# A change to a kernel

A Trainium2 kernel in raw Bass. Each change is traced through the code before it is run; then its result is given, and at the end why.

## The inputs

From the reference program:

~~~python
kernel_name = 'mk_xattn_ffn_d1_seqx_r2_35db0b'
~~~

The reference program's inputs, by name, type and shape:

~~~text
x: float32 [8, 1024, 512]
ctx_1024: float32 [8, 64, 512]
L0_xattn_ln_l_w: float32 [512]
L0_xattn_ln_l_b: float32 [512]
L0_xattn_ln_c_w: float32 [512]
L0_xattn_ln_c_b: float32 [512]
L0_xattn_Wq: float32 [512, 1024]
L0_xattn_Wkv: float32 [512, 2048]
L0_xattn_Wo: float32 [1024, 512]
L0_xattn_bo: float32 [512]
L0_ffn_clip_x: float32 [1]
L0_ffn_clip_down: float32 [1]
L0_ffn_w_gate: float32 [1408, 512]
L0_ffn_w_up: float32 [1408, 512]
L0_ffn_w_down: float32 [512, 1408]
~~~

## The kernel

This version passes the check below. Parts that the changes do not touch are left out, as marked.

~~~python
import numpy as np
import concourse.bass as bass
import concourse.mybir as mybir
from contextlib import ExitStack
fp32 = mybir.dt.float32
fp16 = mybir.dt.float16
bf16 = mybir.dt.bfloat16
i32 = mybir.dt.int32
ALU = mybir.AluOpType
ACT = mybir.ActivationFunctionType
AX = mybir.AxisListType
P = 128
NB, NTOK, D = 8, 1024, 512
SEQ, H, DH = 64, 16, 64
INNER = H * DH
FF = 1408
GT = 512
NG = NB * NTOK // GT
TT = GT // P
DC = D // P
IC = INNER // P
KT = 8
KS = SEQ // KT
FT = FF // P
NCTX = NB * SEQ
EPS = 1e-5
CLIP = 11.0
QMAX = 127.0
MAGIC = 1.5 * 2.0 ** 23
# ... lines 30 to 42 left out
def rsqrt(nc, dve, y, v, t, sem, base):
    k = [0]
    def done(ins):
# ... lines 46 to 49 left out
    for _ in range(3):
# ... lines 51 to 58 left out
class Counter:
    def __init__(self, eng, sem):
        self.eng, self.sem, self.n = eng, sem, 0
    def __call__(self, ins):
        self.n += 1
        ins.then_inc(self.sem, 1)
        self.eng.wait_ge(self.sem, self.n)
class Kept:
    pass
def attention(nc, ctx, sem, keep, vectors, ctx_in, wq, wkv, wo, x_in, w_gate, w_up, w_down, kv_d, fold_d, x1_d, gate_up_q, down_q):
    sb = lambda n, s, d: ctx.enter_context(nc.sbuf_tensor(n, s, d))
# ... lines 70 to 93 left out
    magic = keep.magic
# ... lines 95 to 117 left out
    reach = sb("amax_all", [P, 8], fp32)
    SL, SB, SC, WK, WQ, WV, WO = 0, 1, 2, 4, 5, 6, 7
# ... lines 120 to 134 left out
    const_turned, step, sig = sem("const_turned"), sem("open_step"), sem("clip_exp")
# ... lines 136 to 147 left out
    ln_step, ln_y, y_hi, y_lo = sem("ln_step"), sem("ln_y"), sem("y_hi"), sem("y_lo")
# ... lines 149 to 151 left out
    prob, prob_hi, prob_lo = sem("prob"), sem("prob_hi"), sem("prob_lo")
    x_biased, x_scaled = sem("x_biased"), sem("x_scaled")
    outs, outs_taken, x1_step, x1_seen = sem("outs"), sem("outs_taken"), sem("x1_step"), sem("x1_seen")
# ... lines 155 to 158 left out
    keep.done = dict(magic_set=magic_set, scores=scores, m_psum=m_psum, v_psum=v_psum, f_spilled=f_spilled, x1_stored=x1_stored, x1_seen=x1_seen)
# ... lines 160 to 173 left out
    def wait(eng, s, v):
        if v > 0:
            eng.wait_ge(s, v)
# ... lines 177 to 196 left out
    def on_sync(sp):
# ... lines 198 to 229 left out
        def turn(g, t):
            sp.wait_ge(y_lo, 4 * g + t + 1)
            if t == 0:
                wait(sp, scores, 8 * (g - 1))
            sp.dma_start_transpose(yT[:, g % 2, :, :, t * P:(t + 1) * P].rearrange("p a c n -> p (a c) n"),
                                   y16[:, t % 2].rearrange("p a n -> p (a n)")).then_inc(y_turned[t % 2], 16)
        def spill_fold(b):
            for k in range(4):
                for a in range(2):
                    sp.wait_ge((v_hi, v_lo)[a], 8 * b + 2 * k + 2)
                    if k == 0 and a == 0:
                        wait(sp, fold_loaded, 32 * b)
                    sp.dma_start(fold_units[a, k], stage[:, k, a]).then_inc(fold_spilled[k], 16)
        def load_fold(b, s):
            wait(sp, outs, 4 * s)
# ... lines 245 to 248 left out
        def load_unit(u):
            wait(sp, f_rounded, u)
# ... lines 251 to 266 left out
        def store_x1(g):
            sp.wait_ge(x1_seen, g + 1)
# ... lines 269 to 284 left out
        for s in range(STEPS):
# ... lines 286 to 302 left out
            if s == NG - 1:
                keep.fetch(sp)
# ... lines 305 to 310 left out
    def on_gpsimd(pool):
        do = Counter(pool, made)
        do(nc.gpsimd.memset(keep.ident32[:], 0.0))
        do(nc.gpsimd.affine_select(out=keep.ident32[:], in_=keep.ident32[:], compare_op=ALU.not_equal, fill=1.0,
                                   base=0, pattern=[[-1, P]], channel_multiplier=1))
        nc.gpsimd.memset(magic[:, 0:1], MAGIC).then_inc(magic_set, 1)
        nc.gpsimd.memset(magic[:, 1:2], -MAGIC).then_inc(magic_set, 1)
        def bias(g, t):
            pool.wait_ge(ln_y, 4 * g + t + 1)
            nc.gpsimd.tensor_tensor(x[:, g % 4, t], x[:, g % 4, t], keep.bo[:], ALU.add).then_inc(x_biased, 1)
        def add_up(g, t):
            pool.wait_ge(exps, 8 * g + t + 1)
            if t == 1:
                wait(pool, sums_turned, g)
                nc.gpsimd.tensor_tensor(esum[:], E[:, g % 2, 0], E[:, g % 2, 1], ALU.add).then_inc(sums, 1)
            else:
                pool.wait_ge(sums, 7 * g + t - 1)
                nc.gpsimd.tensor_tensor(esum[:], esum[:], E[:, g % 2, t], ALU.add).then_inc(sums, 1)
# ... lines 329 to 331 left out
                nc.gpsimd.tensor_copy(cTv[:, a, c].rearrange("p (b s t) -> p b s t", b=NB, s=KS),
                                      cT[:, a, c].rearrange("p (b t s) -> p b s t", b=NB, s=KS)).then_inc(made, 1)
        pool.wait_ge(ld_misc, 48)
        for t in range(TT):
# ... lines 336 to 344 stand in the diff
                    bias(s + 1, t)
    def on_scalar(act):
        def high_y(g, t):
            act.wait_ge(ln_y, 4 * g + t + 1)
            wait(act, y_turned[t % 2], 32 * g + 16 * (t // 2))
            nc.scalar.activation(y16[:, t % 2, 0], y[:, t % 2], ACT.Copy).then_inc(y_hi, 1)
        def fold_key(b, u):
            act.wait_ge(m_psum, 8 * b + u + 1)
            nc.scalar.activation(M2[:, 0, u // 2, :, u % 2, :], ring[u % 4][:].rearrange("p (t u) -> p t u", t=KT),
                                 ACT.Copy, scale=mcol[:, u // 2:u // 2 + 1]).then_inc(m_hi, 1)
        def fold_value(b, q):
            act.wait_ge(v_psum, 8 * b + q + 1)
            if q == 0:
                wait(act, prob_lo, 16 * b)
            nc.scalar.activation(stage[:, q // 2, 0, q % 2], value_product(b, q)[:], ACT.Copy, scale=VALUE_GAIN).then_inc(v_hi, 1)
        def fold(s, u):
            if keys_folded_in(s) is not None:
                fold_key(keys_folded_in(s), u)
            elif values_folded_in(s) is not None:
                fold_value(values_folded_in(s), u)
        def cap(g, t):
            act.wait_ge(scores, 8 * g + t + 1)
            if g % 2 == 1:
                act.wait_ge(fold_spilled[t // 2], 32 * ((g - 1) // 2) + 32)
            else:
                wait(act, prob_lo, 8 * (g - 2) + t + 1)
            k = 8 * (g // 2) + t
            if t == 0 and g == 0:
                act.wait_ge(biases, 1)
            nc.scalar.activation(E[:, g % 2, t], ring[t % 4][:], ACT.Relu, scale=keep.score_scale[:],
                                 bias=keep.score_bias[:, k:k + 1]).then_inc(capped, 1)
        def floor(g, t):
            act.wait_ge(capped, 8 * g + t + 1)
            nc.scalar.activation(E[:, g % 2, t], E[:, g % 2, t], ACT.Relu, scale=-1.0, bias=keep.bounds[:, 0:1]).then_inc(floored, 1)
        def exp(g, t):
            act.wait_ge(floored, 8 * g + t + 1)
            nc.scalar.activation(E[:, g % 2, t], E[:, g % 2, t], ACT.Exp, bias=keep.bounds[:, 1:2]).then_inc(exps, 1)
        def high(g, t):
# ... lines 383 to 386 left out
            if g == NG - 1:
                act.wait_ge(scores, KT * NG)
            else:
                wait(act, outs, 4 * (g - 1) if t < PSLOTS - KT else 4 * g)
            nc.scalar.activation(probs(g, 0, t), E[:, g % 2, t], ACT.Copy).then_inc(prob_hi, 1)
        def rescale(g):
# ... lines 393 to 395 left out
            nc.scalar.activation(x[:, g % 4], x[:, g % 4], ACT.Copy, scale=keep.out_unscale[:]).then_inc(x_scaled, 1)
        def scale_unit(u):
            act.wait_ge(f_known, u + 1)
            for k in range(2) if u < FT else range(1):
                part = slice(k * D, (k + 1) * D) if u < FT else slice(0, FF)
                nc.scalar.activation(raw[:, part], raw[:, part], ACT.Identity, scale=inv[:, k:k + 1], bias=magic[:, 0:1]).then_inc(f_scaled, 1)
# ... lines 402 to 406 left out
        def weight_high(kind, c):
# ... lines 408 to 411 left out
            nc.scalar.activation(w16[kind][:, 0, c], (wk32, wv32)[kind][:, c], ACT.Copy,
                                 scale=sc[:, 0, (WK, WV)[kind]:(WK, WV)[kind] + 1]).then_inc(w_hi, 1)
# ... lines 414 to 416 left out
        def q_high(n):
# ... lines 418 to 420 left out
            nc.scalar.activation(keep.wqT16[:, 0, n, :], ring[n % 4][:], ACT.Copy, scale=sc[:, 0, WQ:WQ + 1]).then_inc(q_hi, 1)
        def wo_high(k):
            if k == 0:
                act.wait_ge(scales, 5)
            nc.scalar.activation(keep.wo16[:, 0, 2 * k:2 * k + 2], wo32[:, 2 * k:2 * k + 2], ACT.Copy, scale=sc[:, 0, WO:WO + 1]).then_inc(o_hi, 1)
        act.wait_ge(magic_set, 2)
        nc.scalar.activation(warm[:], magic[:, 0:1], ACT.Identity)
# ... lines 428 to 430 left out
        for c in range(DC):
            act.wait_ge(c_turned, c + 1)
            taken = nc.scalar.activation(cT[:, 0, c, :], ring[c][:], ACT.Identity, scale=ccol[:, 0, c:c + 1], bias=ccol[:, 1, c:c + 1])
            if c == 1:
                taken.then_inc(c_full, 1)
            else:
                nc.scalar.activation(cf[:, c], ring[c][:], ACT.Identity, scale=ccol[:, 0, c:c + 1], bias=ccol[:, 1, c:c + 1]).then_inc(c_full, 1)
# ... lines 438 to 456 left out
        nc.scalar.activation(keep.clips[:], keep.clips[:], ACT.Exp, scale=-1.0).then_inc(sig, 1)
# ... lines 458 to 468 left out
                rescale(0)
            if n >= 6:
                high_y(1, n - 6)
                wo_high(n - 6)
# ... lines 473 to 481 stand in the diff
                exp(s, t)
                if s == 0:
                    if t in (0, 2):
                        wo_high(2 + t // 2)
# ... lines 486 to 504 left out
        for t in range(2, KT):
            high(NG - 1, t)
    def on_vector(dve):
        ln = Counter(dve, ln_step)
        def norm_stats(g, tiles=range(TT)):
            dve.wait_ge(x_loaded[g % 4], 16 * (g // 4) + 16)
            wait(dve, ln_step, ln.n)
# ... lines 512 to 519 left out
        def norm_rstd(first, last):
            part = slice(norm_slot(first), norm_slot(last) + 1)
            dve.wait_ge(ln_step, ln.n)
            ln(nc.vector.tensor_scalar(rv[:, part], mv[:, part, :, 1], 1.0 + EPS, EPS * EPS, ALU.mult, ALU.add))
            rsqrt(nc, dve, rs[:, part], rv[:, part], rt[:, part], ln_step, ln.n)
            ln.n += RSQRT_OPS
            ln(nc.vector.tensor_scalar(rs[:, part], rs[:, part], LN_GAIN, None, ALU.mult))
        def norm_rows(g, t):
            wait(dve, y_lo, 4 * g + t - 1)
            j = norm_slot(g)
            nc.vector.tensor_scalar(y[:, t % 2], x[:, g % 4, t], mv[:, j, t, 0:1], rs[:, j, t:t + 1], ALU.subtract, ALU.mult).then_inc(ln_y, 1)
        def low_y(g, t):
            dve.wait_ge(y_hi, 4 * g + t + 1)
            nc.vector.tensor_tensor(y16[:, t % 2, 1], y[:, t % 2], y16[:, t % 2, 0], ALU.subtract).then_inc(y_lo, 1)
        def fold_key(b, u):
            dve.wait_ge(m_hi, 8 * b + u + 1)
            nc.vector.scalar_tensor_tensor(M2[:, 1, u // 2, :, u % 2, :], ring[u % 4][:].rearrange("p (t u) -> p t u", t=KT),
                                           mcol[:, u // 2:u // 2 + 1], M2[:, 0, u // 2, :, u % 2, :], ALU.mult, ALU.subtract).then_inc(m_lo, 1)
        def fold_value(b, q):
            dve.wait_ge(v_hi, 8 * b + q + 1)
            nc.vector.scalar_tensor_tensor(stage[:, q // 2, 1, q % 2], value_product(b, q)[:], VALUE_GAIN, stage[:, q // 2, 0, q % 2],
                                           ALU.mult, ALU.subtract).then_inc(v_lo, 1)
# ... lines 542 to 546 left out
        def invert(g):
# ... lines 548 to 550 left out
            nc.vector.tensor_reduce(dsum[:], esumT[:], AX.X, ALU.add).then_inc(dens, 1)
            dve.wait_ge(dens, g + 1)
            nc.vector.reciprocal(rsum[:], dsum[:]).then_inc(rdens, 1)
            dve.wait_ge(rdens, g + 1)
            wait(dve, prob, 8 * g)
            nc.vector.transpose(pd[:].rearrange("p (n s) -> p n s", s=KS),
                                rsum[:].rearrange("p (n a) -> p n a", a=1).broadcast_to((P, GT // KS, KS))).then_inc(rden_turned, 1)
# ... lines 558 to 562 left out
        def low(g, t):
            dve.wait_ge(prob_hi, 8 * g + t + 1)
            nc.vector.tensor_tensor(probs(g, 1, t), E[:, g % 2, t], probs(g, 0, t), ALU.subtract).then_inc(prob_lo, 1)
        def take_sum(g, t):
# ... lines 567 to 569 left out
            xt, row = x[:, g % 4, t], keep.rows[:, TT * g + t]
            nc.vector.tensor_tensor_reduce(xt, po[t % 2][:], xt, keep.out_scale[:], -3e38,
                                           ALU.add, ALU.max, row[:, 2:3]).then_inc(outs_taken, 1)
        def take_stats(g, t):
            xt, row = x[:, g % 4, t], keep.rows[:, TT * g + t]
            dve.wait_ge(outs_taken, 4 * g + t + 1)
            nc.vector.bn_stats(st1[:, t, :], xt).then_inc(x1_step, 1)
# ... lines 577 to 579 left out
            if t == TT - 1:
                ins.then_inc(x1_seen, 1)
            elif g == NG - 1:
                ins.then_inc(keep.row_known, 1)
# ... lines 584 to 586 left out
        def unit_range(u):
            dve.wait_ge(f_loaded, 16 * (2 * min(u + 1, FT) + max(u + 1 - FT, 0)))
            if u < FT:
                scale = keep.row_scale[:, :, :].rearrange("p w t -> p (w t)")[:, 2 * u:2 * u + 2]
                src = raw[:, 0:2 * D].rearrange("p (t d) -> p t d", t=2)
            else:
                scale, src = keep.down_scale[:, u - FT:u - FT + 1], raw[:]
# ... lines 594 to 605 left out
        do = Counter(dve, step)
# ... lines 607 to 685 left out
        def split_q_bias():
# ... lines 687 to 689 left out
            for h in range(2):
                rows = slice(64 * h, 64 * h + 64)
                own = [q_parts_flat[rows, a].rearrange("p (j z s) -> p j z s", j=2, s=KS)[:, :, 0:16:5, :] for a in range(2)]
                spread = qb[rows, :].rearrange("p (j i s) -> p j i s", j=2, s=1).broadcast_to((64, 2, 4, KS))
# ... lines 694 to 702 left out
        def score_biases():
# ... lines 704 to 707 left out
            nc.vector.tensor_scalar(keep.score_bias[:], keep.score_bias[:], tmp[:, 2:3], CLIP, ALU.mult, ALU.add).then_inc(biases, 1)
        def output_scales():
# ... lines 710 to 712 left out
            nc.vector.reciprocal(keep.out_unscale[:], keep.out_scale[:]).then_inc(out_known, 1)
# ... lines 714 to 722 left out
        for c in range(DC):
# ... lines 724 to 726 left out
            nc.vector.tensor_tensor(cT[:, 1, c, :], cf[:, c], cT[:, 0, c, :], ALU.subtract).then_inc(c_lo, 1)
# ... lines 728 to 752 left out
        for n in range(IC):
# ... lines 754 to 756 left out
            if n < 4:
                low_y(0, n)
# ... lines 759 to 775 left out
            if n == 7:
                low_y(1, 0)
                low_y(1, 1)
        for s in range(NG):
            more = s + 1 < NG
            for t in range(KT):
# ... lines 782 to 788 left out
                if s > 0 and t == (4 if s == 1 else 6):
                    low(s - 1, KT - 1)
                if s == 0:
# ... lines 792 to 795 left out
                    if t in (3, 5):
                        low_y(1, 2 + t // 4)
# ... lines 798 to 801 left out
                if s == 1:
                    if t in (2, 3):
                        norm_stats(2, (2 * t - 4, 2 * t - 3))
                    if t == 4:
                        norm_rows(2, 0)
                        norm_rows(2, 1)
# ... lines 808 to 815 stand in the diff
                if t < 2:
                    norm_stats(s + 1, (2 * t, 2 * t + 1))
                if t == 2:
                    norm_aggregates(s + 1)
                    norm_rstd(s + 1, s + 1)
                for k in LOW_BESIDE[t]:
                    low_y(s + 1, k)
                for k in NORM_BESIDE[t]:
                    norm_rows(s + 1, k)
            if s == 0:
                invert(0)
                continue
# ... lines 828 to 835 stand in the diff
                norm_rows(2, 3)
                low_y(2, 2)
                low_y(2, 3)
            if s <= UNITS:
# ... lines 840 to 852 left out
        last = NG - 1
        unit_range(last - 1)
        invert(last)
        take(last - 1, 0)
        for t in range(3):
            divide(last, t)
        low(last, 0)
        take(last - 1, 1)
        low(last, 1)
        for t in range(3, 5):
            divide(last, t)
            low(last, t - 1)
        take_sum(last - 1, 2)
        for t in range(5, KT):
            divide(last, t)
            low(last, t - 1)
# ... lines 869 to 891 stand in the diff
                pe.wait_ge(m_lo, 4 + t + 1)
            elif keys_folded_in(s - 1) is not None:
                pe.wait_ge(m_lo, 8 * keys_folded_in(s - 1) + 4 + t + 1)
            elif s > 1 and values_folded_in(s - 1) is not None:
# ... lines 896 to 911 left out
        def fold_keys(b, c):
# ... lines 913 to 918 left out
            elif b == 0:
# ... lines 920 to 923 left out
            w = slice(c * P, (c + 1) * P)
            for q in range(IC):
                for n, (i, j) in enumerate(SPLITS):
                    for h in range(2):
                        at = slice(64 * h, 64 * h + 64)
                        out = ring[(u + h) % 4][:].rearrange("p (t q s) -> p t q s", t=KT, q=IC)[:, :, q, :]
                        ins = nc.tensor.matmul(out, keep.wqT16[at, i, q, w],
                                               kb[at, j, q, :].rearrange("p (t s) -> p t s", t=KT),
# ... lines 932 to 934 left out
        def fold_values(b, k):
# ... lines 936 to 949 left out
            for n, (i, j) in enumerate(SPLITS):
                for h in range(2):
                    at = slice(64 * h, 64 * h + 64)
# ... lines 953 to 965 left out
        def output(g, t):
# ... lines 967 to 970 left out
            wait(pe, outs_taken, 4 * g + t - 1)
# ... lines 972 to 979 left out
            for k in range(KT):
                if t == 0:
                    pe.wait_ge(prob_lo, 8 * g + k + 1)
# ... lines 983 to 988 left out
        def run_in(count):
            half = keep.ident32[:].bitcast(bf16)
            for _ in range(count):
                nc.tensor.matmul(po[0][:, 0:2 * P], half[:, 0:P], half, start=True, stop=True)
# ... lines 993 to 995 left out
        def spread_rows(slot, to, count):
            pe.wait_ge(spread_in, count)
            nc.tensor.matmul(to, ones[:], diag[:, slot], start=True, stop=True).then_inc(spread_out, 1)
# ... lines 999 to 1027 left out
        def bias_product():
            pe.wait_ge(qb_split, 2)
            for i in range(4):
                for m, (a, b) in enumerate(SPLITS):
                    for h in range(2):
                        rows = slice(64 * h, 64 * h + 64)
# ... lines 1034 to 1048 left out
        nc.tensor.transpose(misc[:, 0:4 * DC], vec_rows, keep.ident32[0:4 * DC, 0:4 * DC]).then_inc(const_turned, 1)
# ... lines 1050 to 1087 left out
        for s in range(NG):
            more = s + 1 < NG
            for t in range(KT):
# ... lines 1091 to 1101 left out
def ffn(nc, ctx, sem, keep, gate_up_q, down_q, x1_d, h_d, out):
    sb = lambda n, s, d: ctx.enter_context(nc.sbuf_tensor(n, s, d))
    w = keep.w
    done = keep.done
    xa2 = sb("xa", [P, 2, TT, D], fp32)
    xq = sb("xq", [P, TT, D], bf16)
    xqT = sb("xqT", [P, 2, DC, GT], bf16)
    sg = sb("sg", [P, 4, GT], fp32)
    xa3 = sb("xa3", [P, 2, TT, D], fp32)
    gate_scale = sb("gate_scale", [P, FT], fp32)
    rowq, rtmp, rvar, far, one = keep.rowq, keep.rtmp, keep.rvar, keep.far, keep.one
    hscale = sb("hscale", [P, FT], fp32)
# ... lines 1114 to 1116 left out
    magic = keep.magic
    ones = sb("ones", [P, P], fp32)
    diag = sb("scale_diag", [P, DC, P], fp32)
    hb = sb("hb", [P, 5, FT, GT], fp32)
    hq = w[:, 0:2].rearrange("p j (i n) -> p j i n", n=GT)
# ... lines 1122 to 1129 stand in the diff
    w_turned = [sem(f"w_turned{k}") for k in range(3)]
    d_spread = sem("d_spread")
    step, range_in, range_all = sem("rows_step"), sem("range_in"), sem("range_all")
# ... lines 1133 to 1141 stand in the diff
    h_loaded = [sem(f"h_loaded{k}") for k in range(5)]
    r_loaded = [sem(f"r_loaded{k}") for k in range(5)]
    out_stored = [sem(f"out_stored{k}") for k in range(5)]
# ... lines 1145 to 1151 stand in the diff
    taken_as = lambda q: KEPT + q if q < 5 else q - 5
    h_slot = lambda q: HOME[KEPT + q % 5]
    BY_SCALAR = (FT - 2, FT)
    scaled_by = lambda q, m: (FT * q + m if q < 2 else 2 * FT + (FT + 2) * (q - 2) + m)
    THIRDS = ((0, 4), (4, 8), (8, FT))
# ... lines 1157 to 1160 left out
    sums_of = lambda q: pu if q % 2 == 0 else pg
    def wait(eng, s, v):
        if v > 0:
            eng.wait_ge(s, v)
    def fetch(sp):
        sp.wait_ge(done["f_spilled"], 16 * FT)
        sp.wait_ge(done["m_psum"], 8 * NB)
        sp.wait_ge(done["v_psum"], 8 * NB)
        for k in range(2):
            sp.dma_start_transpose((wg, wu)[k], gate_up_q[k * FF:(k + 1) * FF]).then_inc(w_turned[k], 16)
        sp.wait_ge(done["scores"], KT * NG)
# ... lines 1172 to 1206 stand in the diff
            sp.dma_start_transpose(wd, down_q).then_inc(w_turned[2], 16)
        def turn(g):
            sp.wait_ge(x_rounded, g)
            wait(sp, ups, FT * (g - 1))
            for t in range(TT):
                sp.dma_start_transpose(xqT[:, g % 2, :, t * P:(t + 1) * P], xq[:, t]).then_inc(x_turned[g % 2], 16)
# ... lines 1213 to 1216 left out
        def load_r(q):
            slot = r_slot(q)
            wait(sp, out_stored[slot], 16 * (q // 5))
            sp.dma_start(xa[slot], x1_d[taken_as(q)]).then_inc(r_loaded[slot], 16)
# ... lines 1221 to 1236 left out
        sp.wait_ge(ups, NG * FT)
# ... lines 1238 to 1241 left out
        for q in range(NG):
# ... lines 1243 to 1245 left out
            if q < NG - 1:
                sp.wait_ge(added, 2 * q + 2)
                sp.wait_ge(added_too, 2 * q + 2)
                sp.dma_start(og[taken_as(q)], xa[slot]).then_inc(out_stored[slot], 16)
            else:
                for t in range(TT):
                    if t < 2:
                        sp.wait_ge(added, 2 * q + t + 1)
                    else:
                        sp.wait_ge(added_too, 2 * q + t - 1)
                    sp.dma_start(og[taken_as(q)][:, t], xa[slot][:, t]).then_inc(out_stored[slot], 16)
            if 1 < q < NG - 3:
                load_r(q + 3)
# ... lines 1259 to 1286 stand in the diff
            slot = r_slot(q)
            pool.wait_ge(r_loaded[slot], 16 * (q // 5) + 16)
            for t in range(2):
                pool.wait_ge(down_taken, 4 * q + t + 1)
                nc.gpsimd.tensor_tensor(xa[slot][:, t], xa[slot][:, t], sg[:, t], ALU.add).then_inc(added, 1)
    def on_scalar(act):
        def silu(n):
            act.wait_ge(gates, n + 1)
# ... lines 1295 to 1308 stand in the diff
        act.wait_ge(down_scales, 1)
        for q in range(NG):
            slot = h_slot(q)
            if q >= 5:
                act.wait_ge(h_loaded[slot], 16 * len(THIRDS) * (q // 5))
            for m in range(FT):
                nc.scalar.activation(hb[:, slot, m], hb[:, slot, m], ACT.Identity, scale=hscale[:, m:m + 1], bias=magic[:, 0:1]).then_inc(h_scaled, 1)
            if q > 1:
                act.wait_ge(h_scaled, scaled_by(q, FT))
                wait(act, downs, 4 * (q - 1))
                for m in range(*BY_SCALAR):
                    nc.scalar.activation(hq[:, q % 2, m], hb[:, slot, m], ACT.Identity, bias=magic[:, 1:2]).then_inc(h_scaled, 1)
    def on_vector(dve):
# ... lines 1322 to 1362 stand in the diff
                dve.wait_ge(a_loaded[j], 16 * (g // 2) + 16)
                for t in range(TT):
                    k = 4 * g + t
                    nc.vector.tensor_scalar(xa[j][:, t], xa[j][:, t], rows[:, k:k + 1, 0], rowq[:, k:k + 1], ALU.subtract, ALU.mult).then_inc(x_step, 1)
            if part == 1:
                dve.wait_ge(x_step, TT + 5 * (g - 1) + 4)
                nc.vector.tensor_scalar(xa[j], xa[j], QMAX, -QMAX - 1.0, ALU.min, ALU.max).then_inc(x_step, 1)
            if part == 2:
                dve.wait_ge(x_step, TT + 5 * (g - 1) + 5)
                if g > 1:
                    dve.wait_ge(x_turned[1 - j], 64 * (g // 2))
                nc.vector.tensor_scalar(xq[:], xa[j], MAGIC, MAGIC, ALU.add, ALU.subtract).then_inc(x_rounded, 1)
        def hidden(g, i):
            n = FT * g + i
            dve.wait_ge(silus, n + 1)
            dve.wait_ge(ups, n + 1)
            nc.vector.tensor_tensor(hb[:, HOME[g], i], pu[n % 4][:], sg[:, n % 4], ALU.mult).then_inc(hs, 1)
        def reach(g, i):
            dve.wait_ge(hs, FT * g + i + 1)
            nc.vector.tensor_reduce(hmax_g[:, i:i + 1], hb[:, HOME[g], i], AX.X, ALU.max, apply_absolute_value=True).then_inc(reaches, 1)
        for slot in range(4):
            dve.wait_ge(done["x1_stored"][slot], 16 * NG // 4)
        for c in range(DC):
            nc.vector.tensor_scalar(diag[:, c], keep.ident32[:], keep.down_scale[:, c:c + 1], None, ALU.mult).then_inc(ones_set, 1)
        for g in range(NG):
            if HOME[g] < 2:
                wait(dve, h_stored[HOME[g]], 16 * stores_of(HOME[g], g))
            for i in range(FT):
                hidden(g, i)
                if i > 0:
                    reach(g, i - 1)
                if i in (1, 2, 3) and g + 1 < NG:
                    round_x(g + 1, i - 1)
            reach(g, FT - 1)
# ... lines 1397 to 1399 left out
        do_(nc.vector.tensor_tensor(hmax[:], hmax[:], hscale[:], ALU.mult))
        nc.vector.tensor_reduce(one[:, 1:2], hmax[:], AX.X, ALU.max).then_inc(range_in, 1)
        dve.wait_ge(range_all, 2)
        do_(nc.vector.tensor_tensor(one[:, 6:7], one[:, 5:6], keep.clips[:, 1:2], ALU.mult))
        do_(nc.vector.reciprocal(one[:, 7:8], one[:, 6:7]))
        nc.vector.tensor_scalar(hscale[:], hscale[:], one[:, 7:8], None, ALU.mult).then_inc(down_scales, 1)
        dve.wait_ge(d_spread, 1)
        do_(nc.vector.tensor_scalar(down[:], pg[0][:], one[:, 6:7], None, ALU.mult))
        def round_h(q, n):
            m0, m1 = parts(q)[n]
            by_scalar = q > 1 and m1 == FT
            last = BY_SCALAR[0] if by_scalar else m1
            dve.wait_ge(h_scaled, scaled_by(q, last))
            wait(dve, downs, 4 * (q - 1))
            nc.vector.tensor_scalar(hq[:, q % 2, m0:last], hb[:, h_slot(q), m0:last], MAGIC, QMAX, ALU.subtract, ALU.min).then_inc(h_step, 1)
# ... lines 1415 to 1417 left out
            nc.vector.tensor_scalar(hq[:, q % 2, m0:m1], hq[:, q % 2, m0:m1], -QMAX - 1.0, QMAX, ALU.max, ALU.min).then_inc(h_rounded, 1)
        def scale_down(q, t):
            dve.wait_ge(downs, 4 * q + t + 1)
            wait(dve, added if t < 2 else added_too, 2 * (q - 1) + t % 2 + 1)
            nc.vector.tensor_tensor(sg[:, t], sums_of(q)[t][:], down[:], ALU.mult).then_inc(down_taken, 1)
        def add_rows(q, t):
# ... lines 1424 to 1427 left out
            nc.vector.tensor_tensor(xa[slot][:, t], xa[slot][:, t], sg[:, t], ALU.add).then_inc(added_too, 1)
# ... lines 1429 to 1445 left out
                scale_down(q, t)
                if t >= 2 and q == NG - 1:
                    add_rows(q, t)
    def on_tensor(pe):
# ... lines 1450 to 1489 stand in the diff
        for c in range(DC):
# ... lines 1491 to 1497 stand in the diff
        for q in range(BY_BLOCK):
            for m in range(FT):
                for n, (m0, m1) in enumerate(parts(q)):
                    if m0 == m:
                        pe.wait_ge(h_rounded, parts_before(q) + n + 1)
# ... lines 1503 to 1508 left out
        for q in range(BY_BLOCK, NG):
            for t in range(TT):
                pe.wait_ge(down_taken, 4 * (q - 2) + t + 1)
                for m in range(FT):
                    part = [n for n, (m0, m1) in enumerate(parts(q)) if m0 == m]
                    if t == 0 and part:
                        pe.wait_ge(h_rounded, parts_before(q) + part[0] + 1)
# ... lines 1516 to 1518 left out
def program(nc, x, ctx_in, ln_l_w, ln_l_b, ln_c_w, ln_c_b, wq, wkv, wo, bo, clip_x, clip_down, w_gate, w_up, w_down, out):
    with ExitStack() as ctx:
        sb = lambda n, s, d: ctx.enter_context(nc.sbuf_tensor(n, s, d))
        keep = Kept()
        keep.ident32 = sb("ident32", [P, P], fp32)
        keep.own_row = sb("own_row", [P, KS], fp32)
        keep.bo = sb("bo", [P, D], fp32)
        keep.clips = sb("clips", [P, 2], fp32)
        keep.row_scale = sb("row_scale", [P, 2, FT], fp32)
        keep.score_bias = sb("score_bias", [P, NCTX // KS], fp32)
        keep.score_scale = sb("score_scale", [P, 1], fp32)
        keep.bounds = sb("score_bounds", [P, 2], fp32)
        keep.out_scale = sb("out_scale", [P, 1], fp32)
        keep.out_unscale = sb("out_unscale", [P, 1], fp32)
        keep.rows = sb("x1_rows", [P, NG * TT, 4], fp32)
        keep.down_scale = sb("down_scale", [P, DC], fp32)
        keep.magic = sb("magic", [P, 2], fp32)
        keep.rowq = sb("rowq", [P, NG * TT], fp32)
        keep.rtmp = sb("rtmp", [P, NG * TT], fp32)
# ... lines 1538 to 1544 stand in the diff
        keep.wo16 = halves[:, 2 * IC * D:4 * IC * D].rearrange("p (a c n) -> p a c n", a=2, c=IC)
        gate_up_q = nc.dram_tensor("gate_up_quant", [2 * FF, D], bf16).ap()
        down_q = nc.dram_tensor("down_quant", [D, FF], bf16).ap()
        kv_d = nc.dram_tensor("kv_parts", [NB, P, 2, 2 * IC * SEQ], fp16).ap()
        fold_d = nc.dram_tensor("value_fold", [2, IC, 16, KT, D], fp16).ap()
        x1_d = nc.dram_tensor("x1_rows_d", [NG, P, TT, D], fp32).ap()
        h_d = nc.dram_tensor("hidden", [NG, P, FT, GT], fp32).ap()
        with ExitStack() as signals:
            sem = lambda n: signals.enter_context(nc.semaphore(n))
            keep.row_known = sem("row_known")
            with ExitStack() as mem:
                first = attention(nc, mem, sem, keep, (ln_l_w, ln_l_b, ln_c_w, ln_c_b, bo, clip_x, clip_down), ctx_in, wq, wkv, wo, x, w_gate, w_up, w_down, kv_d, fold_d, x1_d, gate_up_q, down_q)
            with ExitStack() as mem:
                second = ffn(nc, mem, sem, keep, gate_up_q, down_q, x1_d, h_d, out)
            block = signals.enter_context(nc.Block())
            @block.sync
            def _(sp):
                first[0](sp)
                second[0](sp)
            @block.gpsimd
            def _(pool):
                first[1](pool)
                second[1](pool)
            @block.scalar
            def _(act):
                first[2](act)
                second[2](act)
            @block.vector
            def _(dve):
                first[3](dve)
                second[3](dve)
            @block.tensor
            def _(pe):
                first[4](pe)
# ... lines 1579 to 1601 left out
~~~

## The check

Each version is built for the chip and then run in the instruction-level simulator with its race detector on. The run must end, and the outputs must be finite and agree with the reference within bounds. A version can fail by a data race, a semaphore race, a deadlock, NaN or inf, wrong values, a read of memory that it has not written, or a refusal by the build. The simulator fills memory that was never written with NaN and refuses most reads of bytes that still belong to an earlier tile.

## Change 1, to the kernel above

~~~diff
--- before.py
+++ after.py
@@ -336,9 +336,16 @@
             bias(0, t)
         for s in range(NG):
             more = s + 1 < NG
-            if s > 0 and more:
+            if s > 1 and more:
                 pool.wait_ge(prob_lo, 8 * s)
             for t in range(1, KT):
+                if s == 1:
+                    if t == 1:
+                        pool.wait_ge(prob_lo, 3)
+                    elif t == 2:
+                        pool.wait_ge(prob_lo, 5)
+                    elif t == 3:
+                        pool.wait_ge(y_lo, 4 * 2 + TT)
                 add_up(s, t)
             if more:
                 for t in range(TT):
@@ -473,9 +480,12 @@
         for s in range(NG):
             more = s + 1 < NG
             for t in range(KT):
-                cap(s, t)
+                if s == 0 or t < KT - 1:
+                    cap(s, t)
                 for k in highs_beside(s, t):
                     high(s - 1, k)
+                if s > 0 and t == KT - 2:
+                    cap(s, KT - 1)
                 floor(s, t)
                 if s > 0 and row_beside(s, t) is not None:
                     high_y(s + 1, row_beside(s, t))
@@ -808,8 +818,6 @@
                     if t == 6:
                         low_y(2, 0)
                         norm_rows(2, 2)
-                    if t == 7:
-                        low_y(2, 1)
                     continue
                 if not more:
                     continue
@@ -828,8 +836,7 @@
             if not more:
                 continue
             take(s - 1, 0)
-            if s > 1:
-                low_y(s + 1, 3)
+            low_y(s + 1, 3 if s > 1 else 1)
             for u in FOLD_AFTER[0]:
                 fold(s, u)
             if s == 1:
@@ -869,23 +876,25 @@
         low(last, KT - 1)
         take_stats(last - 1, 2)
         take(last - 1, 3)
-        keep.range_of_rows(dve, 0, TT * last)
-        keep.top_of_rows(dve, TT * last)
+        keep.range_of_rows(dve, TT * last)
         take(last, 0)
+        keep.normalise(dve)
         take(last, 1)
         round_unit(last - 1)
         take(last, 2)
-        keep.seed_rows(dve)
         for k, half in enumerate(OUT_HALVES):
             xt = x[:, last % 4, TT - 1, half]
             dve.wait_ge(outs, 4 * last + TT + k)
             nc.vector.tensor_tensor_reduce(xt, (po[1], misc)[k][:, half], xt, keep.out_scale[:], -3e38,
-                                           ALU.add, ALU.max, keep.reach_cols[:, k:k + 1]).then_inc(outs_taken, 1)
+                                           ALU.add, ALU.max, keep.ends[:, k:k + 1]).then_inc(outs_taken, 1)
             dve.wait_ge(outs_taken, 4 * last + TT + k)
             nc.vector.bn_stats(st1[:, k, :], xt).then_inc(x1_step, 1)
-            nc.vector.tensor_reduce(keep.reach_cols[:, 2 + k:3 + k], xt, AX.X, ALU.min)
+            if k == 0:
+                nc.vector.tensor_reduce(keep.ends[:, 2:3], xt, AX.X, ALU.min)
+                keep.reach_of_rows(dve)
         dve.wait_ge(x1_step, 4 * last + TT + 1)
         nc.vector.bn_aggr(keep.rows[:, TT * NG - 1, 0:2], st1[:, 0:2, :].rearrange("p k s -> p (k s)")).then_inc(x1_seen, 1)
+        nc.vector.tensor_reduce(keep.ends[:, 3:4], xt, AX.X, ALU.min).then_inc(keep.row_known, 1)
     def on_tensor(pe):
         def ring_free(s, t):
             if s == 0:
@@ -1122,8 +1131,10 @@
     xa = [xa2[:, 0], xa2[:, 1],
           xqT[:, :, :, :].rearrange("p j c n -> p (j c n)").bitcast(fp32).rearrange("p (t d) -> p t d", t=TT), xa3[:, 0], xa3[:, 1]]
     r_slot = lambda q: (2 + q) % 5
-    pg = [ctx.enter_context(nc.psum_tensor(f"pg{i}", [P, 512], fp32)) for i in range(4)]
-    pu = [ctx.enter_context(nc.psum_tensor(f"pu{i}", [P, 512], fp32)) for i in range(4)]
+    bank = [ctx.enter_context(nc.psum_tensor(f"bank{i}", [P, 512], fp32)) for i in range(8)]
+    pg, pu = [bank[0], bank[5], bank[1], bank[2]], [bank[6], bank[7], bank[3], bank[4]]
+    first_turned = bank[1:5]
+    BY_CHUNK = 2
     wg = w[:, 0].rearrange("p (c i) -> p c i", c=DC)
     wu = w[:, 1].rearrange("p (c i) -> p c i", c=DC)
     wd = w[:, 2].rearrange("p (t n) -> p t n", t=FT)
@@ -1133,9 +1144,7 @@
     a_loaded = [sem("a_loaded0"), sem("a_loaded1")]
     x_step, x_rounded = sem("x_step"), sem("x_rounded")
     x_turned = [sem("x_turned_even"), sem("x_turned_odd")]
-    x_scaled0, x_turned0 = sem("x_scaled0"), sem("x_turned0")
-    x_kept0, x_kept_too = sem("x_kept_by_scalar"), sem("x_kept_by_vector")
-    first_known, seeded, x_centred, far_step = sem("first_rows_known"), sem("rows_seeded"), sem("x_centred"), sem("far_step")
+    x_scaled0, x_turned0, x_kept0 = sem("x_scaled0"), sem("x_turned0"), sem("x_kept0")
     gates, ups, silus, hs, reaches, hmaxs = sem("gates"), sem("ups"), sem("silus"), sem("hs"), sem("reaches"), sem("hmaxs")
     h_stored = [sem("h_stored0"), sem("h_stored1")]
     scales_ready, ones_set = sem("scales_ready"), sem("ones_set")
@@ -1145,7 +1154,6 @@
     down_scales, h_scaled, h_step, h_rounded = sem("down_scales"), sem("h_scaled"), sem("h_step"), sem("h_rounded")
     downs, down_taken, added, added_too = sem("downs"), sem("down_taken"), sem("added_by_pool"), sem("added_by_dve")
     og = out.rearrange("b (j p t) d -> (b j) p t d", j=2, p=P)
-    token_halves = (slice(0, GT // 2), slice(GT // 2, GT))
     HOME = [0, 1] * (NG // 2 - 3) + [0, 4, 2, 3, 0, 1]
     KEPT = NG - 5
     stores_of = lambda slot, g: sum(1 for k in range(min(g, KEPT)) if HOME[k] == slot)
@@ -1172,35 +1180,37 @@
         for g in range(2):
             sp.dma_start(xa[g], x1_d[g]).then_inc(a_loaded[g], 16)
     do = [0]
-    def range_of_rows(dve, first, last):
+    def reach(c, stats, far, spare):
+        c(nc.vector.tensor_tensor(far, stats[:, :, 2], stats[:, :, 0], ALU.subtract))
+        c(nc.vector.tensor_tensor(spare, stats[:, :, 0], stats[:, :, 3], ALU.subtract))
+        c(nc.vector.tensor_tensor(far, far, spare, ALU.max))
+    def range_of_rows(dve, count):
         c = Counter(dve, step)
-        c.n = do[0]
-        part = slice(first, last)
+        part = slice(0, count)
         stats = keep.rows[:, part]
-        dve.wait_ge(done["x1_seen"], last // TT)
+        dve.wait_ge(done["x1_seen"], count // TT)
         c(nc.vector.tensor_scalar(rvar[:, part], stats[:, :, 1], EPS, None, ALU.add))
         rsqrt(nc, dve, rowq[:, part], rvar[:, part], rtmp[:, part], step, c.n)
         c.n += RSQRT_OPS
-        c(nc.vector.tensor_tensor(far[:, part], stats[:, :, 2], stats[:, :, 0], ALU.subtract))
-        c(nc.vector.tensor_tensor(rtmp[:, part], stats[:, :, 0], stats[:, :, 3], ALU.subtract))
-        c(nc.vector.tensor_tensor(far[:, part], far[:, part], rtmp[:, part], ALU.max))
-        c(nc.vector.tensor_tensor(far[:, part], far[:, part], rowq[:, part], ALU.mult))
+        reach(c, stats, far[:, part], rtmp[:, part])
+        c(nc.vector.scalar_tensor_tensor(far[:, part], far[:, part], keep.clips[:, 0:1], rowq[:, part], ALU.mult, ALU.mult))
+        c(nc.vector.tensor_reduce(keep.last_far[:, TT:TT + 1], far[:, part], AX.X, ALU.max))
         do[0] = c.n
-    late = slice(NG * TT - TT, NG * TT - 1)
-    def top_of_rows(dve, count):
-        dve.wait_ge(step, do[0])
-        nc.vector.tensor_reduce(keep.reach_cols[:, 4:5], far[:, 0:count], AX.X, ALU.max).then_inc(first_known, 1)
-    def seed_rows(dve):
+    def normalise(dve):
+        dve.wait_ge(a_loaded[0], 16)
+        for t in range(TT):
+            nc.vector.tensor_scalar(xa[0][:, t], xa[0][:, t], keep.rows[:, t:t + 1, 0], rowq[:, t:t + 1], ALU.subtract, ALU.mult).then_inc(x_step, 1)
+    def reach_of_rows(dve):
         c = Counter(dve, step)
         c.n = do[0]
+        part = slice(NG * TT - TT, NG * TT - 1)
         dve.wait_ge(keep.row_known, TT - 1)
-        c(nc.vector.tensor_scalar(rvar[:, late], keep.rows[:, late, 1], EPS, None, ALU.add))
-        nc.vector.tensor_scalar(rowq[:, late].bitcast(i32), rvar[:, late].bitcast(i32), -0.5, float(0x5F3759DF), ALU.mult, ALU.add).then_inc(seeded, 1)
+        reach(c, keep.rows[:, part], far[:, part], rtmp[:, part])
         do[0] = c.n
-    keep.fetch, keep.range_of_rows, keep.top_of_rows, keep.seed_rows = fetch, range_of_rows, top_of_rows, seed_rows
+    keep.fetch, keep.range_of_rows, keep.normalise, keep.reach_of_rows = fetch, range_of_rows, normalise, reach_of_rows
     def on_sync(sp):
         def load_a(g):
-            sp.wait_ge(x_rounded, g - 2) if g > 2 else sp.wait_ge(x_turned0, TT)
+            sp.wait_ge(x_rounded, g - 2) if g > 2 else sp.wait_ge(x_kept0, DC)
             sp.dma_start(xa[g % 2], x1_d[g]).then_inc(a_loaded[g % 2], 16)
         def turn_weights(k):
             sp.wait_ge(done["f_spilled"], 16 * UNITS)
@@ -1259,28 +1269,12 @@
         for k in range(5):
             whole = sum(1 for q in range(NG - 1) if r_slot(q) == k)
             sp.wait_ge(out_stored[k], 16 * whole + (16 * TT if k == r_slot(NG - 1) else 0))
-    FAR_STEPS = 16
     def on_gpsimd(pool):
         pool.wait_ge(done["magic_set"], 2)
         nc.gpsimd.partition_all_reduce(one[:, 10:11], magic[:, 0:1], P, bass.bass_isa.ReduceOp.max)
         def over_partitions(k):
             pool.wait_ge(range_in, k + 1)
             nc.gpsimd.partition_all_reduce(one[:, 4 + k:5 + k], one[:, k:k + 1], P, bass.bass_isa.ReduceOp.max).then_inc(range_all, 1)
-        pool.wait_ge(first_known, 1)
-        pool.wait_ge(a_loaded[0], 16)
-        for t in range(TT):
-            nc.gpsimd.tensor_scalar(xa[0][:, t], xa[0][:, t], keep.rows[:, t:t + 1, 0], rowq[:, t:t + 1], ALU.subtract, ALU.mult).then_inc(x_centred, 1)
-        c = Counter(pool, far_step)
-        v, y, t3, stats, reach_of = rvar[:, late], rowq[:, late], rtmp[:, late], keep.rows[:, late], keep.reach_cols[:, 5:11].rearrange("p (k t) -> p k t", k=2)
-        pool.wait_ge(seeded, 1)
-        for _ in range(3):
-            c(nc.gpsimd.tensor_tensor(t3, v, y, ALU.mult))
-            c(nc.gpsimd.tensor_tensor(t3, t3, y, ALU.mult))
-            c(nc.gpsimd.tensor_scalar(t3, t3, -0.5, 1.5, ALU.mult, ALU.add))
-            c(nc.gpsimd.tensor_tensor(y, t3, y, ALU.mult))
-        for k in range(2):
-            c(nc.gpsimd.tensor_tensor(reach_of[:, k], stats[:, :, 2 + k], stats[:, :, 0], ALU.subtract))
-            c(nc.gpsimd.tensor_tensor(reach_of[:, k], reach_of[:, k], y, ALU.mult))
         over_partitions(0)
         over_partitions(1)
         for q in range(NG):
@@ -1295,14 +1289,10 @@
             wait(act, hs, n - 3)
             nc.scalar.activation(sg[:, n % 4], pg[n % 4][:], ACT.Silu, scale=gate_scale[:, n % FT:n % FT + 1]).then_inc(silus, 1)
         nc.scalar.activation(one[:, 11:12], magic[:, 1:2], ACT.Silu)
-        act.wait_ge(x_centred, TT)
+        act.wait_ge(x_turned0, DC)
         act.wait_ge(scales_ready, 1)
-        for t in (1, 2):
-            nc.scalar.activation(xa[0][:, t], xa[0][:, t], ACT.Identity, scale=one[:, 3:4], bias=magic[:, 0:1]).then_inc(x_scaled0, 1)
-        for t in (0, 1, 3):
-            act.wait_ge(x_turned0, t + 1)
-            nc.scalar.activation(xqT[:, 0, :, t * P:(t + 1) * P], pu[t][:].rearrange("p (c n) -> p c n", c=DC),
-                                 ACT.Identity, bias=magic[:, 1:2]).then_inc(x_kept0, 1)
+        for c in range(1, DC):
+            nc.scalar.activation(xa[0][:, c], first_turned[c][:], ACT.Identity, scale=one[:, 3:4], bias=magic[:, 0:1]).then_inc(x_scaled0, 1)
         act.wait_ge(scales_ready, 2)
         for n in range(NG * FT):
             silu(n)
@@ -1322,41 +1312,46 @@
         rows = keep.rows
         do_ = Counter(dve, step)
         do_.n = do[0]
-        at = NG * TT - 1
-        half_var, root, t1, ends = rvar[:, at:at + 1], rowq[:, at:at + 1], rtmp[:, at:at + 1], keep.reach_cols[:, 0:4]
+        late = slice(NG * TT - TT, NG * TT)
+        v, y, t4 = rvar[:, late], rowq[:, late], rtmp[:, late]
+        def beside(ins):
+            do_.n += 1
+            ins.then_inc(step, 1)
+            return do_.n
         dve.wait_ge(done["x1_seen"], NG)
-        do_(nc.vector.tensor_scalar(half_var, rows[:, at, 1:2], EPS, 0.5, ALU.add, ALU.mult))
-        do_(nc.vector.tensor_scalar(root.bitcast(i32), half_var.bitcast(i32), -0.5, float(0x5F3759DF - 2 ** 22 - 2 ** 31), ALU.mult, ALU.add))
-        for _ in range(3):
-            do_(nc.vector.tensor_scalar(t1, root, half_var, root, ALU.mult, ALU.mult))
-            do_(nc.vector.tensor_scalar(root, t1, 1.5, root, ALU.subtract, ALU.mult))
-        do_(nc.vector.tensor_scalar(ends, ends, rows[:, at, 0:1], root, ALU.subtract, ALU.mult))
-        dve.wait_ge(far_step, FAR_STEPS)
-        nc.vector.tensor_reduce(one[:, 0:1], keep.reach_cols[:], AX.X, ALU.max, apply_absolute_value=True).then_inc(range_in, 1)
+        do_(nc.vector.tensor_scalar(v, rows[:, late, 1], EPS, None, ALU.add))
+        seeded = beside(nc.vector.tensor_scalar(y.bitcast(i32), v.bitcast(i32), -0.5, float(0x5F3759DF), ALU.mult, ALU.add))
+        dve.wait_ge(keep.row_known, TT)
+        centred = beside(nc.vector.tensor_scalar(keep.ends[:], keep.ends[:], rows[:, NG * TT - 1, 0:1], None, ALU.subtract))
+        dve.wait_ge(step, seeded)
+        spread = beside(nc.vector.tensor_tensor(t4, v, y, ALU.mult))
+        dve.wait_ge(step, centred)
+        beside(nc.vector.tensor_reduce(far[:, NG * TT - 1:NG * TT], keep.ends[:], AX.X, ALU.max, apply_absolute_value=True))
+        dve.wait_ge(step, spread)
+        do_(nc.vector.tensor_tensor(t4, t4, y, ALU.mult))
+        do_(nc.vector.scalar_tensor_tensor(t4, t4, -10.0 / 3.0, t4, ALU.add, ALU.mult))
+        do_(nc.vector.scalar_tensor_tensor(y, t4, 5.0, y, ALU.add, ALU.mult))
+        do_(nc.vector.tensor_tensor(t4, v, y, ALU.mult))
+        do_(nc.vector.scalar_tensor_tensor(t4, t4, -0.5 * 0.375 ** 3, y, ALU.mult, ALU.mult))
+        do_(nc.vector.scalar_tensor_tensor(y, t4, 1.5 * 0.375, y, ALU.add, ALU.mult))
+        do_(nc.vector.scalar_tensor_tensor(keep.last_far[:, 0:TT], far[:, late], keep.clips[:, 0:1], y, ALU.mult, ALU.mult))
+        nc.vector.tensor_reduce(one[:, 0:1], keep.last_far[:], AX.X, ALU.max).then_inc(range_in, 1)
         dve.wait_ge(range_all, 1)
-        do_(nc.vector.tensor_tensor(one[:, 2:3], one[:, 4:5], keep.clips[:, 0:1], ALU.mult))
-        nc.vector.reciprocal(one[:, 3:4], one[:, 2:3]).then_inc(scales_ready, 1)
-        dve.wait_ge(x_centred, TT)
+        nc.vector.reciprocal(one[:, 3:4], one[:, 4:5]).then_inc(scales_ready, 1)
         dve.wait_ge(scales_ready, 1)
-        def scale0(t):
-            do_(nc.vector.tensor_scalar(xa[0][:, t], xa[0][:, t], one[:, 3:4], MAGIC, ALU.mult, ALU.add))
-        def bound0(t):
-            nc.vector.tensor_scalar(xa[0][:, t], xa[0][:, t], MAGIC - QMAX - 1.0, MAGIC + QMAX, ALU.max, ALU.min).then_inc(x_step, 1)
-        scale0(0)
-        bound0(0)
-        dve.wait_ge(x_scaled0, 1)
-        bound0(1)
-        scale0(3)
-        dve.wait_ge(x_scaled0, 2)
-        bound0(2)
-        bound0(3)
-        dve.wait_ge(x_turned0, 3)
-        nc.vector.tensor_scalar(xqT[:, 0, :, 2 * P:3 * P], pu[2][:].rearrange("p (c n) -> p c n", c=DC), MAGIC, None, ALU.subtract).then_inc(x_kept_too, 1)
+        for c in range(DC):
+            if c == 0:
+                dve.wait_ge(x_turned0, DC)
+                do_(nc.vector.tensor_scalar(xa[0][:, c], first_turned[c][:], one[:, 3:4], MAGIC, ALU.mult, ALU.add))
+            else:
+                dve.wait_ge(x_scaled0, c)
+            do_(nc.vector.tensor_scalar(xa[0][:, c], xa[0][:, c], MAGIC - QMAX - 1.0, MAGIC + QMAX, ALU.max, ALU.min))
+            nc.vector.tensor_scalar(xqT[:, 0, c], xa[0][:, c], MAGIC, None, ALU.subtract).then_inc(x_kept0, 1)
+        nc.vector.tensor_scalar(gate_scale[:], keep.row_scale[:, 0, :], one[:, 4:5], None, ALU.mult).then_inc(scales_ready, 1)
         do_(nc.vector.tensor_scalar(rowq[:], rowq[:], one[:, 3:4], None, ALU.mult))
         nc.vector.memset(hmax[:], 0.0).then_inc(ones_set, 1)
         nc.vector.memset(ones[:], 1.0).then_inc(ones_set, 1)
-        do_(nc.vector.tensor_scalar(hscale[:], keep.row_scale[:, 1, :], one[:, 2:3], None, ALU.mult))
-        nc.vector.tensor_scalar(gate_scale[:], keep.row_scale[:, 0, :], one[:, 2:3], None, ALU.mult).then_inc(scales_ready, 1)
+        do_(nc.vector.tensor_scalar(hscale[:], keep.row_scale[:, 1, :], one[:, 4:5], None, ALU.mult))
         def round_x(g, part):
             j = g % 2
             if part == 0:
@@ -1450,40 +1445,38 @@
         def up(g, i):
             n = FT * g + i
             at = slice(i * P, (i + 1) * P)
-            if i == 0 and g > 0:
+            if i == 0:
                 pe.wait_ge(x_turned[g % 2], 64 * ((g + 1) // 2))
-            if n >= 4:
-                wait(pe, silus, n - 3)
-                for c in range(DC):
-                    ins = nc.tensor.matmul(pg[n % 4][:], wg[:, c, at], xqT[:, g % 2, c], start=(c == 0), stop=(c == DC - 1))
-                ins.then_inc(gates, 1)
-            if n == 0:
-                pe.wait_ge(w_turned[1], 16)
+            wait(pe, silus, n - 3)
+            for c in range(DC):
+                ins = nc.tensor.matmul(pg[n % 4][:], wg[:, c, at], xqT[:, g % 2, c], start=(c == 0), stop=(c == DC - 1))
+            ins.then_inc(gates, 1)
             wait(pe, hs, n - 3)
             for c in range(DC):
                 ins = nc.tensor.matmul(pu[n % 4][:], wu[:, c, at], xqT[:, g % 2, c], start=(c == 0), stop=(c == DC - 1))
             ins.then_inc(ups, 1)
-        def run_in(k, count):
+        def run_in(k, count, to):
             for _ in range(count):
-                nc.tensor.matmul(pg[1][:], w[:, k, 0:P], w[:, k, 0:GT], start=True, stop=True)
+                nc.tensor.matmul(to[:], w[:, k, 0:P], w[:, k, 0:GT], start=True, stop=True)
+        pe.wait_ge(x_step, TT)
+        for c in range(DC):
+            for t in range(TT):
+                ins = nc.tensor.transpose(first_turned[c][:, t * P:(t + 1) * P], xa[0][:, t, c * P:(c + 1) * P], keep.ident32[:])
+            ins.then_inc(x_turned0, 1)
         pe.wait_ge(w_turned[0], 16)
-        run_in(0, 30)
-        for t in range(TT):
-            pe.wait_ge(x_step, t + 1)
-            for c in range(DC):
-                ins = nc.tensor.transpose(pu[t][:, c * P:(c + 1) * P], xa[0][:, t, c * P:(c + 1) * P], keep.ident32[:])
-            ins.then_inc(x_turned0, 1)
-        for k, half in enumerate(token_halves):
-            pe.wait_ge(x_kept0, 2 + k)
-            if k == 1:
-                pe.wait_ge(x_kept_too, 1)
-            for i in range(4):
-                for c in range(DC):
-                    ins = nc.tensor.matmul(pg[i][:, half], wg[:, c, i * P:(i + 1) * P], xqT[:, 0, c, half], start=(c == 0), stop=(c == DC - 1))
-                if k == 1:
-                    ins.then_inc(gates, 1)
+        run_in(0, 19, pu[1])
+        pe.wait_ge(w_turned[1], 16)
+        for c in range(DC):
+            pe.wait_ge(x_kept0, c + 1)
+            for i in range(BY_CHUNK):
+                at = slice(i * P, (i + 1) * P)
+                gate = nc.tensor.matmul(pg[i][:], wg[:, c, at], xqT[:, 0, c], start=(c == 0), stop=(c == DC - 1))
+                both = nc.tensor.matmul(pu[i][:], wu[:, c, at], xqT[:, 0, c], start=(c == 0), stop=(c == DC - 1))
+                if c == DC - 1:
+                    gate.then_inc(gates, 1)
+                    both.then_inc(ups, 1)
         for g in range(NG):
-            for i in range(FT):
+            for i in range(BY_CHUNK if g == 0 else 0, FT):
                 up(g, i)
         pe.wait_ge(silus, NG * FT)
         pe.wait_ge(ones_set, 2 + DC)
@@ -1491,7 +1484,7 @@
             ins = nc.tensor.matmul(pg[0][:, c * P:(c + 1) * P], ones[:], diag[:, c], start=True, stop=True)
         ins.then_inc(d_spread, 1)
         pe.wait_ge(w_turned[2], 16)
-        run_in(2, 18)
+        run_in(2, 18, pg[1])
         def down_part(q, t, m):
             return nc.tensor.matmul(sums_of(q)[t][:], hq[:, q % 2, m, t * P:(t + 1) * P], wd[:, m], start=(m == 0), stop=(m == FT - 1))
         pe.wait_ge(hs, NG * FT)
@@ -1538,7 +1531,8 @@
         keep.rvar = sb("rvar", [P, NG * TT], fp32)
         keep.far = sb("far", [P, NG * TT], fp32)
         keep.one = sb("one", [P, 12], fp32)
-        keep.reach_cols = sb("reach_cols", [P, 11], fp32)
+        keep.ends = sb("last_row_ends", [P, 4], fp32)
+        keep.last_far = sb("last_far", [P, TT + 1], fp32)
         keep.w = sb("w", [P, 3, FT * D], bf16)
         halves = keep.w[:, :, :].rearrange("p k n -> p (k n)").bitcast(fp16)
         keep.wqT16 = halves[:, 0:2 * IC * D].rearrange("p (a c n) -> p a c n", a=2, c=IC)
~~~

### Trace

1. The diff, in order.
 - Pool: the step-1 wait on `prob_lo` 8 becomes waits on 3, 5 and then `y_lo` 12.
 - Scalar: for s>0, `cap(s, 7)` moves into t=6.
 - Vector: `low_y(2,1)` moves behind `take(0,0)`.
 - Vector tail: `normalise`, `reach_of_rows`, `keep.ends`, and `row_known` reaching 4.
 - ffn: PSUM names are remapped over `bank[0..7]`, and semaphores are removed.
 - Row-range helpers, the `load_a` wait, the Pool far-steps, group 0 scaling on Scalar and Vector, the PE start, and `keep.last_far`.

2. Pool waits. Can `add_up(1,3)` waiting for `y_lo` 12 close a cycle? Increment 12 is `low_y(2,3)`. On Vector it follows the s=1 loop, `take(0,0)`, `low_y(2,1)`, folds, `norm_rows(2,3)` and `low_y(2,2)`. Sums of group 1 are needed by `invert(1)`. The printed lines from `if s == 0: invert(0)` to `low_y(2, 3)` hold no `invert(1)`, so it comes later. 3 and 5 are `low(0,2)` and `low(0,4)`, earlier still. The data `add_up` touches stays guarded by `exps` and `sums_turned`. Vector's place for turning the group 1 sums is left out.

3. `low_y(2,1)`. `norm_rows(2,3)` waits for `y_lo` 4*2+3-1=10. At t=6 `low_y(2,0)` gives 9, enough for `norm_rows(2,2)`, and the moved call gives 10 before `norm_rows(2,3)`. Buffer `y[:,1]` is therefore read before it is overwritten. `high_y(2,3)` needs `ln_y` 12, which already lay behind `take(0,0)`, so Scalar gains no later dependency. For s>1 the call remains `low_y(s+1,3)`.

4. `cap(s,7)` early. Count: cap 6 gives 8s+7, cap 7 gives 8s+8; `floor(s,6)` waits for 8s+7 and `floor(s,7)` for 8s+8. For odd s the wait is `fold_spilled[7//2=3]`, the same semaphore and value that `cap(s,6)` already met. For even s it is `prob_lo` 8(s-2)+8, a `low` issued during step s-1. The new demand is `scores(s,7)` before `floor(s,6)`. Ring slot 3 was emptied by `cap(s,3)`, and `high(s-1,7)` comes earlier on Scalar, so `low(s-1,7)` is not held back by `floor` or `exp` of tile 6. The PE loop body is left out; nothing printed makes score 7 need `exp(s,6)`.

5. Vector tail. `range_of_rows(dve, 60)` waits for `x1_seen` 15, which `take(14,3)` supplies. `far*clip*rowq` is maximised into `last_far[:,4]`. `normalise` then waits for `a_loaded[0]` 16. Does Sync reach it? `fetch` waits for `f_spilled` 16*11, `m_psum`, `v_psum` and all scores. Unit 14 is rounded only after `normalise`, but 11 units suffice for the wait inside `fetch`. Scores of group 15 precede `outs` of that group, which `take(15,0)` already needed. Sync lines 286 to 302 before `fetch` are left out; a spill of unit 14 there would hang, yet nothing printed shows one, and `turn_weights` is where all `UNITS` are awaited.

6. `reach_of_rows` waits for `row_known` 3, from `take_stats(15,0..2)`, all earlier on Vector. It writes `far` columns 60..62. Column 63 comes from `keep.ends`: columns 0 and 1 are the max accumulators, 2 is the k=0 minimum, 3 the last minimum that raises `row_known` to 4. The ffn waits for 4 before subtracting the mean. All four columns are written first.

7. Numbered steps: with base n, `v` is n+1 (waited), seed n+2, centred n+3, spread n+4, the abs-max n+5. The spread waits for the seed, the abs-max for centred, the next product for n+4 and then its own n+6. `do_.n` counts these through `beside`, so no threshold slips, and every increment of `step` comes from Vector.

8. Arithmetic. With s=v*y*y: t4=s²-10s/3, then y'=(s²-10s/3+5)y. The cubic correction is 3/8 of that, so y'=Y/0.375. Then t4=-0.5*0.375³*v*y'², and (t4+1.5*0.375)*y' = 1.5Y-0.5vY³. This is a Newton step on Y, and the order is right. `one[:,4]` now already contains the clip, and its users changed from `one[:,2]` to `one[:,4]`: reciprocal, `gate_scale`, `hscale`.

9. `x_step`: `normalise` gives 4, as the four bounds did, so `TT + 5*(g-1)+4` still holds. Group 0 is normalised with unscaled `rowq`, and the multiplication of `rowq` by `one[:,3]` comes later, so no value is scaled twice.

10. PE start. Sixteen fp32 transposes fill `first_turned[c]`, [128,512], one bank each, from all four tiles. Only after `x_turned0` 4 do Scalar (c=1..3) and Vector (c=0) overwrite `xa[0][:,c]`; the width is 512 either way. The engines read banks 2, 3, 4 and 1, so no bank meets two readers. `x_scaled0` runs 1..3 and `x_kept0` 1..4. `load_a(2)` waits for `x_kept0` 4, after the last read of `xa[0]`.

11. Chunked matmuls: c=0..3 interleave groups on banks 0, 5, 6, 7. The Trainium skill's PSUM page says a first matmul clears only its own bank and quadrants, so the open groups do not disturb each other. At c=3 `gates` and `ups` reach 2 in order. `up(0,2)` then writes banks 1 and 3, and `up(0,3)` banks 2 and 4; `x_kept0` 4 covers all four evacuations. n=4 waits for `silus` 1 and `hs` 1. The dropped guard `g > 0` is never needed because i starts at 2. Group 1 waits for `x_turned[1]` 64.

12. Are banks 1..4, and bank 7 of `run_in`, free while Vector still reads `po` and `misc` in the attention tail? PE reaches them once `x_step` is 4, before `take(15,2)` need have run. The PSUM skill page makes a TensorE write beside a Vector read of one bank × quadrant an error. Attention's bank order is left out. The earlier version already ran `run_in` on bank 1 at that point. The choice of 1..4, with 0, 5, 6 kept until `x_kept0`, fits a four-bank ring there, whose last readers precede `outs`. Bank 7 is not closed by printed lines.

13. Removed names: `x_centred`, `far_step`, `first_known`, `seeded`, `x_kept_too` lose their waits together with their increments. `load_a` and Scalar switch to live semaphores. Storage goes from 44 bytes to 16+20, which is negligible. New operands are `[P,1]` scalars with fp32 tensors on Vector, and PSUM is read by Vector and Scalar only.

14. Weighing: counts, arithmetic and orders agree. The riskiest new access is the early PE write into banks 1..4 and 7 beside the attention tail, ordered by `pe.wait_ge(x_step, TT)` only as far as the unseen bank layout allows. Next is Vector's new wait on `a_loaded[0]`. No printed line leads to a failure, so the forecast is a pass, with a race as the leading alternative.

Verdict before the run: it passes the check (chance of passing: 72 in 100).

### Result

The version passed the check. It also gave the right result on a Trainium2 chip.

## Why change 1 passed

A near version failed with a data race:

~~~text
PsumBankConflict: PSUM bank conflict (core 0): PE WRITE(bank7) and the earlier DVE READ(bank7) both use PSUM bank 7, partitions 0-31, and nothing orders them: the earlier instruction is DVE instruction #1902 and engine PE is only synchronized with DVE instructions through #1898.
Prior Instruction I-7945 : DVE TensorTensor wait:S[ups]>=174 out=[dt.float32@hb_set+9728:[[28160, 128], [1, 512]]] in=[dt.float32@bank7_set:[[512, 128], [1, 512]], dt.float32@sg_set+512:[[2048, 128], [1, 512]]] op=AluOpType.mult  update:S[hs]++1
[cut]
~~~

From that version to this one:

~~~diff
--- before.py
+++ after.py
@@ -1456,7 +1456,7 @@
                 ins = nc.tensor.matmul(pu[n % 4][:], wu[:, c, at], xqT[:, g % 2, c], start=(c == 0), stop=(c == DC - 1))
             ins.then_inc(ups, 1)
-        def run_in(k, count):
+        def run_in(k, count, to):
             for _ in range(count):
-                nc.tensor.matmul(pu[1][:], w[:, k, 0:P], w[:, k, 0:GT], start=True, stop=True)
+                nc.tensor.matmul(to[:], w[:, k, 0:P], w[:, k, 0:GT], start=True, stop=True)
         pe.wait_ge(x_step, TT)
         for c in range(DC):
@@ -1465,5 +1465,5 @@
             ins.then_inc(x_turned0, 1)
         pe.wait_ge(w_turned[0], 16)
-        run_in(0, 19)
+        run_in(0, 19, pu[1])
         pe.wait_ge(w_turned[1], 16)
         for c in range(DC):
@@ -1485,5 +1485,5 @@
         ins.then_inc(d_spread, 1)
         pe.wait_ge(w_turned[2], 16)
-        run_in(2, 18)
+        run_in(2, 18, pg[1])
         def down_part(q, t, m):
             return nc.tensor.matmul(sums_of(q)[t][:], hq[:, q % 2, m, t * P:(t + 1) * P], wd[:, m], start=(m == 0), stop=(m == FT - 1))
~~~

The easiest break is the warm-up `run_in(2, 18, pg[1])`. PE issues it after `pe.wait_ge(silus, NG * FT)` but before `pe.wait_ge(hs, NG * FT)`.

Its target is `pg[1]`, which this change maps to bank 5. Scalar reads that bank in `silu`, and the wait for all 176 `silus` covers every such read.

The near version wrote `pu[1]`, which is bank 7. The DVE read named in the message waits for `ups` 174, so it is `hidden` with n = 173: 173 % 4 = 1, and its output offset 9728 is slot 1, i = 8, which is group 15. The last `up`, n = 175, waits only for `hs` 172, while this read raises `hs` to 174. The `silus` count does not cover it. The message cuts off the PE instruction; it can only be the k = 2 `run_in`, because no later `up` writes `pu[1]` and `down_part` follows the `hs` wait.

The deciding rule is in the message and the PSUM skill page: a PE write and a DVE read of one bank and quadrant must be ordered. Before the change `run_in` also wrote `pg[1]`, with the same `silus` wait.

The trace in hindsight. The forecast was right. But no step examined the warm-up with k = 2 or its target `pg[1]`, so the real risk was passed over; step 11 stopped at the group loop and step 12 took up only the start of the phase.

Steps 2, 4, 5 and 12 leaned on left-out lines; the four-bank ring of step 12 was a guess. The pass settles, for the simulator, its doubt about banks 1 to 4 and 7 beside the attention tail, and step 5's doubt about `a_loaded[0]`. The chip result was right as well; that does not show which unseen lines order the banks.

To carry over. When PSUM names are remapped or a warm-up matmul's target changes, find the last engine that reads that bank and check that a wait already passed by PE counts that engine's reads: here `silus` for `pg`, `hs` for `pu`.
